# A change to a kernel

A Trainium2 kernel in raw Bass. Each change is traced through the code before it is run; then its result is given, and at the end why.

## The inputs

From the reference program:

~~~python
kernel_name = 'mk_vit_tower_d1_tok_img768_r4_505d01'
~~~

The reference program's inputs, by name, type and shape:

~~~text
x: float32 [32, 3, 96, 96]
L0_tok_stem_w: float32 [96, 3, 4, 4]
L0_tok_stem_b: float32 [96]
L0_tok_bn1_g: float32 [96]
L0_tok_bn1_b: float32 [96]
L0_tok_bn1_m: float32 [96]
L0_tok_bn1_v: float32 [96]
L0_tok_off_w: float32 [32, 96, 4, 4]
L0_tok_off_b: float32 [32]
L0_tok_dcn_w: float32 [192, 96, 4, 4]
L0_tok_dcn_b: float32 [192]
L0_tok_bn2_g: float32 [192]
L0_tok_bn2_b: float32 [192]
L0_tok_bn2_m: float32 [192]
L0_tok_bn2_v: float32 [192]
L0_attn_W_qkv: float32 [192, 576]
L0_attn_W_proj: float32 [192, 192]
L0_attn_b_proj: float32 [192]
L0_attn_gamma: float32 [192]
L0_attn_beta: float32 [192]
L0_attn_random_features: float32 [64, 16]
L0_ffn_Wg: float32 [3, 192]
L0_ffn_W1: float32 [3, 192, 768]
L0_ffn_b1: float32 [3, 768]
L0_ffn_W2: float32 [3, 768, 192]
L0_ffn_b2: float32 [3, 192]
~~~

## The kernel

This version passes the check below. Parts that the changes do not touch are left out, as marked.

~~~python
from contextlib import ExitStack
import numpy as np
import concourse.bass as bass
from concourse import mybir
F32 = mybir.dt.float32
I32 = mybir.dt.int32
ALU = mybir.AluOpType
ACT = mybir.ActivationFunctionType
AX = mybir.AxisListType
IMAGES, CIN, SIDE = 32, 3, 96
STRIDE = 4
C1, C2 = 96, 192
GRID = SIDE // STRIDE
OUT_SIDE = GRID // STRIDE
STEM_K = CIN * STRIDE * STRIDE
STEM_ROWS = 64 + STEM_K
TOK_IMG = OUT_SIDE * OUT_SIDE
TAPS = STRIDE * STRIDE
GROUP = 8
GROUPS = IMAGES // GROUP
SUB = GROUP // 2
ROWS = SUB * GRID
TOK = GROUP * TOK_IMG
SUBTOK = TOK // 2
COLS = TOK * TAPS // 128
FULL = TOK // 128
REST = TOK - 128 * FULL
BATCH = 4
BATCHES = COLS // BATCH
SLOTS = 6
CHUNKS = BATCH * C1 // 128
QUADS = TAPS // BATCH
CELL = 4 * C1
PIXEL = 2 * C1
PAD = GRID
HEADS, DH, M = 12, 16, 64
PAIRS = HEADS // 2
VW = DH + 1
EXPERTS, FF = 3, 768
FCH = FF // 128
TILES = ((0, 108), (108, 108), (216, 72))
TT = 108
ROWTILES = ((0, 128), (128, 128), (256, 32))
SPREAD = 128 * (FULL + 1)
ADDS = ((0, 0), (0, 1), (0, 2), (1, 2), (1, 1), (1, 0), (2, 2), (2, 0), (2, 1))
WIDE = 128
PART = C2 - WIDE
SLOPE = 0.01
EPS = 1e-5
def root_factors():
    lead = 0.27375925
    scale = lead ** 0.25
    factors = ((-0.90371225, 1.70764180), (-4.24306449, 5.26800198))
    return scale, *((b * scale, c * scale * scale) for b, c in factors)
ROOT = root_factors()
def tables():
# ... lines 57 to 61 left out
    py, px = tok % TOK_IMG // OUT_SIDE, tok % OUT_SIDE
# ... lines 63 to 71 left out
    spread_tok = np.concatenate([np.arange(TOK), np.tile(np.arange(128 * FULL, TOK), QUADS - 1)])
# ... lines 73 to 84 left out
def build(nc, a, out):
    a = dict(a)
    w = {n.split("_", 2)[2] if n.startswith("L0_") else n: ap for n, ap in a.items()}
    table = nc.dram_tensor("cells", (PAD + GROUP * GRID * GRID, PIXEL), F32, kind="Internal").ap()
    out_rows = out.rearrange("b t c -> (b t) c")
    with ExitStack() as ctx:
        def sb(name, shape, dt=F32):
            return ctx.enter_context(nc.sbuf_tensor(name, shape, dt))
        def sem(name):
            return ctx.enter_context(nc.semaphore(name))
# ... lines 95 to 144 left out
        QP_END = 3 * HEADS * M + PAIRS * TOK
# ... lines 146 to 180 left out
        HALF = GRID * C1
# ... lines 182 to 188 left out
        ps = [ctx.enter_context(nc.psum_tensor(f"bank{i}", [128, 512], F32)) for i in range(8)]
# ... lines 190 to 195 left out
        x_in, x_second, x_ready, xr_zeroed = sem("x_in"), sem("x_second"), sem("x_ready"), sem("xr_zeroed")
# ... lines 197 to 222 left out
        gate_chain, logit_chain, logit_ready, prob_exp = sem("gate_chain"), sem("logit_chain"), sem("logit_ready"), sem("prob_exp")
        up_mm, gelu_done, down_mm, y_added = sem("up_mm"), sem("gelu_done"), sem("down_mm"), sem("y_added")
        y_biased, stored = sem("y_biased"), sem("stored")
        edges, table_in = sem("edges"), sem("table_in")
        pool_turns, dve_turns = sem("pool_turns"), sem("dve_turns")
        IN_SBUF = 2
        RSQRT = 7
        MOMENTS = 7 + RSQRT
        def running(k):
            if k < IN_SBUF:
                return acc[:, k % 3, :, :, :]
            return ps[k % 2][:, 0:CHUNKS * 128].rearrange("p (i j c) -> p i j c", i=CHUNKS, j=BATCH)
        def ring_slot(k):
            return (k + 3) % SLOTS
        def slot_done(g, k):
            per = [ring_slot(i) for i in range(BATCHES)]
            return 16 * BATCH * (g * per.count(ring_slot(k)) + per[:k + 1].count(ring_slot(k)))
        EARLY = 3
        HALF_CELLS = PAD + (SUB * GRID - 1) * GRID
        DOWN_PLACES = (((7, 0), (4, 0), (4, 256)), ((7, 256), (4, 0), (4, 256)), ((7, 0), (4, 0), (6, 0)))
        def tile_of(k):
            return k // QUADS
        def tokens_out(t):
            return ps[3][:, C2 * t:C2 * (t + 1)] if t < FULL else ps[2][0:REST, 256:256 + C2]
        def down_out(e, t):
            bank, first = DOWN_PLACES[e][t]
            return ps[bank][:, first:first + C2]
        def lower(i):
            return slice(PART * i, PART * (i + 1))
        def up_bank(g, n):
            return ps[(5, 6, 0, 1)[n % 4]] if g == GROUPS - 1 else ps[5 + n % 2]
        def up_free(g, n):
            back = 4 if g == GROUPS - 1 else 2
            return n - back + 1
        def stem_bank(g, n):
            banks = ((2, 3, 4, 7), (4, 7), (7, 4, 3, 2), (0, 1, 2, 3))[g]
            return ps[banks[n % len(banks)]]
        def row_bank(g, u):
            return ps[u % (4 if g == 0 else 2)]
        def bn_done(g, n):
            return (n + 1) // 2 if g == 0 else 6 + 12 * (g - 1) + n
        def alone(g):
            return g in (1, 2)
        def later(g):
            return g > 0
        class Chain:
            def __init__(self, eng, s, g, per, n=0):
                self.eng, self.s, self.g, self.per, self.n = eng, s, g, per, n
            def add(self, ins):
                self.n += 1
                ins.then_inc(self.s, 1)
                return self.n
            def wait(self, n=None):
                self.eng.wait_ge(self.s, self.g * self.per + (self.n if n is None else n))
            def link(self, ins):
                self.add(ins)
                self.wait()
            def end(self):
                assert self.n == self.per, (self.n, self.per)
        def steps(step):
            for g in range(GROUPS):
                step(g, g > 0, g < GROUPS - 1)
        block = ctx.enter_context(nc.Block())
        @block.sync
        def _(sp):
            def load_images(g, s):
                second = (g, s) == (0, 1)
                if later(g):
                    sp.wait_ge(x_ready, 1 if (g, s) == (1, 0) else 2 * g + s)
                for b in range(SUB):
                    img = w["x"][bass.ds(g * GROUP + (SUB * s + b), 1)]
                    sp.dma_start((xs_second if second else xs)[GRID * b:GRID * (b + 1), :, :].rearrange("y (c k) x -> y c (k x)", c=CIN),
                                 img.rearrange("n c (y k) x -> (n y) c (k x)", k=STRIDE)).then_inc(x_second if second else x_in, 16)
            def store_cells(g):
                if later(g):
                    for k in range(BATCHES - SLOTS, BATCHES):
                        sp.wait_ge(gathered[ring_slot(k)], slot_done(g - 1, k))
                for s in range(2):
                    sp.wait_ge(ht_even, 6 * g + 3 * (s + 1))
                    sp.wait_ge(ht_odd, 6 * g + 3 * (s + 1))
                    for slot in range(2):
                        first = PAD + s * SUB * GRID * GRID - slot * GRID
                        dst = table[first:first + ROWS * GRID, slot * C1:(slot + 1) * C1]
                        sp.dma_start(dst.rearrange("(p x) c -> p x c", p=ROWS), ht[:, s, :, :]).then_inc(h_stored[s], 16)
            def store_out(g):
                sp.wait_ge(y_added, 9 * (g + 1))
                for t, (t0, n) in enumerate(ROWTILES):
                    if t == FULL:
                        sp.wait_ge(y_rest, g + 1)
                    sp.dma_start(out_rows[bass.ds(g * TOK + t0, n), :], y[0:n, t, :]).then_inc(stored, 16)
# ... lines 313 to 358 left out
            sp.dma_start(b_down[:, :, :], w["b2"].rearrange("e n -> (e n)").partition_broadcast(128)).then_inc(ld_ffn, 16)
            def step(g, has_last, has_next):
                if g == 2:
                    load_images(3, 0)
                    load_images(3, 1)
                if has_next:
                    store_cells(g + 1)
                if g == 0:
                    load_images(2, 0)
                    load_images(2, 1)
                if has_last:
                    store_out(g - 1)
            steps(step)
            store_out(GROUPS - 1)
            sp.wait_ge(stored, 16 * 3 * GROUPS + 1)
        @block.gpsimd
        def _(pool):
# ... lines 376 to 393 left out
            def pause(g, k):
                if g == 0 and k >= 2:
                    pool.wait_ge(first_corner, k - 1)
                elif g == 0:
# ... lines 398 to 412 left out
            def gather(g):
                pool.wait_ge(idx_ready, 2 * g + 1)
                pool.wait_ge(h_stored[0], 32 * (g + 1))
                for k in range(BATCHES):
                    pause(g, k)
                    if g == 1 and k == EARLY:
                        rearrange_rows(2, 0)
                    if g == 1 and k == EARLY + 2:
                        rearrange_rows(2, 1)
                    if k == EARLY:
# ... lines 423 to 441 left out
            gather(0)
            def step(g, has_last, has_next):
                if g == 2:
                    rearrange_rows(3, 0)
                    rearrange_rows(3, 1)
                if has_next:
                    gather(g + 1)
            steps(step)
        @block.tensor
        def _(pe):
            def stem_x(g, s, first=0, last=3):
                pe.wait_ge(x_ready, 2 * g + s + 1)
                for j in range(first, last):
                    u = 3 * s + j
                    if u >= 2:
                        pe.wait_ge(xt_evac, 6 * g + (u - 1))
                    for i in range(4):
                        mm = pe.transpose(ps[5 + u % 2][0:STEM_ROWS, ROWS * i:ROWS * (i + 1)], xr[:, s, 4 * j + i, :],
                                          ident[0:ROWS, 0:ROWS])
                    mm.then_inc(xt_mm, 1)
            def stem_products(g, s, first=0, last=6):
                for i in range(first, last):
                    n = 6 * s + i
                    pe.wait_ge(xt_evac, 6 * g + (3 * s + i // 2 + 1))
                    if n >= 4 and g == 0 and n % 2:
                        pe.wait_ge(bn_odd, (n - 3) // 2)
                    elif g == 1 and n >= 2:
                        pe.wait_ge(bn_evac, bn_done(g, n - 1))
                    elif n >= 4:
                        pe.wait_ge(bn_evac, bn_done(g, n - 3))
                    elif g == 1 and n == 0:
                        pe.wait_ge(idx_ready, 2)
                    elif g == 2 and n == 1:
                        pe.wait_ge(ln2_chain, 3)
                    elif g == 3 and n == 2:
                        pe.wait_ge(z_evac, 3 * g)
                    at = 64 * (i % 2)
                    pe.matmul(stem_bank(g, n)[0:C1, 0:4 * ROWS], w_stem[at:at + STEM_K, :],
                              xt[at:at + STEM_K, 4 * (i // 2):4 * (i // 2) + 4, :], start=True, stop=True).then_inc(stem_mm, 1)
            def stem_rows(g):
                for s in range(2):
                    for j in range(6):
                        u = 6 * s + j
                        pe.wait_ge(h_ready, 6 * g + (3 * s + j // 2 + 1))
                        if u < 2:
                            if later(g):
                                pe.wait_ge(combined, BATCH * BATCHES * g)
                        elif g == 0 and u < 4:
                            pe.wait_ge((bn_evac, bn_odd)[u % 2], 5)
                        elif g == 0:
                            pe.wait_ge((ht_even, ht_odd)[u % 2], u // 2 - 1)
                        else:
                            pe.wait_ge((ht_even, ht_odd)[u % 2], 6 * g + u // 2)
                        for i in range(4):
                            mm = pe.transpose(row_bank(g, u)[0:ROWS, C1 * i:C1 * (i + 1)], h[:, s, 4 * j + i, :],
                                              ident[0:C1, 0:C1])
                        mm.then_inc(ht_mm, 1)
                    if g == 0 and s == 0:
                        pe.wait_ge(nat_evac, 2)
                    if g >= 2 and s == 0:
                        pe.wait_ge(y_added, 9 * (g - 2) + 5)
                    for kw in range(STRIDE):
                        for kh in range(STRIDE):
                            rhs = bass.AP(h, s * GRID * ROWS + kw * ROWS + kh,
                                          [[2 * GRID * ROWS, C1], [STRIDE, SUB * OUT_SIDE], [STRIDE * ROWS, OUT_SIDE]])
                            mm = pe.matmul(ps[4][32 * kh:32 * kh + 32, SUBTOK * s:SUBTOK * (s + 1)],
                                           w_off[:, STRIDE * kh + kw, :], rhs,
                                           start=(kw == 0), stop=(kw == STRIDE - 1), skip_group_check=True)
                    mm.then_inc(off_mm, 1)
            def offsets_by_token(g):
                pe.wait_ge(part_ready, g + 1)
                for t in range(FULL):
                    pe.matmul(ps[4][:, TOK + 32 * t:TOK + 32 * t + 32], part[:, 128 * t:128 * t + 128],
                              fold[:, :].rearrange("p (j q x) -> p q j x", j=4, q=4),
                              start=True, stop=True, skip_group_check=True)
                for q in range(4):
                    mm = pe.matmul(ps[4][32 * q:32 * q + 32, TOK + 64:TOK + 72], part[:, 128 * FULL:TOK],
                                   fold[:, :].rearrange("p (j q x) -> p j q x", j=4, q=4)[:, :, q, :],
                                   start=True, stop=True, skip_group_check=True)
                mm.then_inc(off_tok, 1)
            def dcn_weights(u):
                if u == 0:
                    pe.wait_ge(dcn_scaled, 8)
                    pe.wait_ge(xt_evac, 6)
                    pe.wait_ge(nat_evac, 3)
                if u >= 3:
                    pe.wait_ge(w_dcn_evac, u - 2)
                for i in range(2):
                    n = 2 * u + i
                    for m in range(2):
                        mm = pe.transpose(ps[5 + u % 3][:, C2 * i + 96 * m:C2 * i + 96 * m + 96],
                                          dcn_perm[:, m, n // CHUNKS, 128 * (n % CHUNKS):128 * (n % CHUNKS) + 128], ident[0:96, 0:96])
                mm.then_inc(w_dcn_mm, 1)
            def dcn_bias():
                pe.wait_ge(w_dcn_evac, 4)
                pe.wait_ge(ones_ready, 1)
                for m in range(2):
                    mm = pe.transpose(ps[5][0:1, 96 * m:96 * m + 96], bn_bias[:, 1 + m:2 + m], ident[0:96, 0:96])
                mm.then_inc(w_dcn_mm, 1)
            def dcn_turn(g, k):
                n = BATCHES * g + k
                pe.wait_ge(combined, BATCH * (n + 1))
                if k >= 1:
                    pe.wait_ge(samp_evac, n)
                elif later(g):
                    pe.wait_ge(rt_copied, g)
                else:
                    pe.wait_ge(ht_even, 6)
                    pe.wait_ge(ht_odd, 6)
                for i in range(CHUNKS):
                    mm = pe.transpose(ps[2][:, 128 * i:128 * i + 128],
                                      acc[:, k % 3, i, :, :].rearrange("p j c -> p (j c)"), ident[:, :])
                mm.then_inc(samp_mm, 1)
            def dcn_products(g, k):
                n, t = BATCHES * g + k, tile_of(k)
                pe.wait_ge(samp_evac, n + 1)
                if k == 0 and later(g):
                    pe.wait_ge(logit_ready, g)
                if t < FULL:
                    for i in range(CHUNKS):
                        mm = pe.matmul(tokens_out(t), samp[:, n % 2, i, :], w_dcn[:, CHUNKS * (k % QUADS) + i, :],
                                       start=(k % QUADS == 0 and i == 0),
                                       stop=(k % QUADS == QUADS - 1 and i == CHUNKS - 1))
                else:
                    for i in range(CHUNKS):
                        for q in range(QUADS):
                            mm = pe.matmul(ps[2][32 * q:32 * q + 32, 0:C2], samp[:, n % 2, i, 32 * q:32 * q + 32],
                                           w_dcn[:, CHUNKS * q + i, :], start=(i == 0), stop=(i == CHUNKS - 1),
                                           skip_group_check=True)
                mm.then_inc(dcn_mm, 1)
            def fold_tokens(g):
                pe.wait_ge(parts_evac, g + 1)
                pe.matmul(tokens_out(FULL), fold[:, :], xn[:, FULL, :], start=True, stop=True).then_inc(rest_mm, 1)
            def fold_experts(g):
                pe.wait_ge(y_added, 9 * (g + 1))
                pe.matmul(ps[7][0:REST, 256:256 + C2], fold[:, :], y_parts[:, :], start=True, stop=True).then_inc(y_folded, 1)
            def last_pieces(g, k):
                if k == 0:
                    up(g, 0, 1)
                elif k == 1:
                    up(g, 0, 2)
                elif k == 2:
                    down(g, 0, 0)
                elif k == 3:
                    spread_gates(g)
                    up(g, 1, 0)
                elif k == 4:
                    down(g, 0, 1)
                elif k == 5:
                    down(g, 0, 2)
                elif k == 6:
                    up(g, 1, 1)
                elif k == 7 and g < GROUPS - 2:
                    up(g, 1, 2)
                elif k == 8 and g < GROUPS - 2:
                    down(g, 1, 2)
            def dcn(g, has_last, has_next):
                for k in range(BATCHES):
                    dcn_turn(g, k)
                    if has_last:
                        last_pieces(g - 1, k)
                    if g == 2 and k == BATCHES - 1:
                        stem_x(g + 1, 0, 0, 2)
                    if g == 0 and k < 6:
                        stem_x(1, k // 3, k % 3, k % 3 + 1)
                    dcn_products(g, k)
                    if g == 0 and k < 6:
                        stem_products(1, k // 3, 2 * (k % 3), 2 * (k % 3) + 2)
                if has_last and has_next:
                    down(g - 1, 1, 1)
                fold_tokens(g)
                if not has_next:
                    up(g - 1, 1, 2)
                    down(g - 1, 1, 2)
                    down(g - 1, 1, 1)
            def channels(g, src, ready, s, tiles):
                for t, (t0, n) in enumerate(tiles):
                    pe.wait_ge(ready, 3 * g + t + 1)
                    for m, (first, last) in enumerate(((0, WIDE), (WIDE, C2))):
                        mm = pe.transpose(ps[m][0:last - first, t0:t0 + n], src[0:n, t, first:last], ident[0:n, 0:n])
                mm.then_inc(s, 1)
            def query_key(g, q, has_next):
                for n in (2 * q, 2 * q + 1):
                    if n >= 3:
                        pe.wait_ge(q_copied, 6 * g + (n - 2))
                        pe.wait_ge(q_squared, 6 * g + (n - 2))
                    elif has_next and n < 2:
                        pe.wait_ge(bn_evac, bn_done(g + 1, 12))
                    elif has_next:
                        pe.wait_ge(idx_ready, 2 * g + 4)
                    elif n == 2:
                        pe.wait_ge(y_added, 9 * (g - 1) + 5)
                    pe.matmul(ps[2 + n % 3][:, 0:TOK], w_qk[:, n, :, :].rearrange("p d c -> p (d c)"),
                              lnT[:, 0, :], start=True, stop=False)
                if q == 0:
                    pe.wait_ge(t2_evac, 3 * (g + 1))
                for i in range(2):
                    pe.matmul(ps[2 + (2 * q + i) % 3][:, 0:TOK], w_qk_rest[lower(i), q, :, :].rearrange("p d c -> p (d c)"),
                              lnT[lower(i), 1, :], start=False, stop=True).then_inc(qk_mm, 1)
            def value(g, first, last):
                for t in range(first, last):
                    t0, n = TILES[t]
                    if t == 2:
                        pe.wait_ge(v_evac, 3 * g + 1)
                    pe.matmul(ps[t % 2][0:n, 0:C2], lnT[:, 0, t0:t0 + n], w_v[:, 0, :], start=True, stop=False)
                for t in range(first, last):
                    t0, n = TILES[t]
                    pe.matmul(ps[t % 2][0:n, 0:C2], lnT[lower(t % 2), 1, t0:t0 + n], w_v[lower(t % 2), 1, :],
                              start=False, stop=True).then_inc(v_mm, 1)
            def qkv(g, has_next):
                pe.wait_ge(t2_evac, 3 * g + 1)
                query_key(g, 0, has_next)
                value(g, 0, 2)
                query_key(g, 1, has_next)
                value(g, 2, 3)
                query_key(g, 2, has_next)
            def features(g):
                pe.wait_ge(v_evac, 3 * (g + 1))
                for u in range(12):
                    if u < 3:
                        pe.wait_ge(q_copied, 6 * g + (5 if u == 0 else 6))
                        pe.wait_ge(q_squared, 6 * g + (5 if u == 0 else 6))
                    if u >= 4:
                        pe.wait_ge(exp_done, 12 * g + (u - 3))
                    bank = ps[u % 4]
                    if u < 6:
                        t0, n = TILES[u // 2]
                        for j in ((0, 1) if u % 2 == 0 else (2,)):
                            mm = pe.matmul(bank[0:n, 256 * (j % 2):256 * (j % 2) + 256], qk[:, 3 + j, t0:t0 + n],
                                           w_feat[:, :], start=True, stop=True)
                    else:
                        p = u - 6
                        mm = pe.matmul(bank[:, 0:TOK], w_feat[:, 128 * (p % 2):128 * (p % 2) + 128], qk[:, p // 2, :],
                                       start=True, stop=True)
                    mm.then_inc(feat_mm, 1)
            def kv_sums(g):
                pe.wait_ge(exp_done, 12 * g + 10)
                for u in range(6):
                    t, b = u // 2, u % 2
                    n = TILES[t][1]
                    ni = n // TOK_IMG
                    if u >= 3:
                        pe.wait_ge(kv_lo, 6 * g + (u - 2))
                        pe.wait_ge(kv_hi, 6 * g + (u - 2))
                    for i in range(3):
                        p = 3 * b + i
                        mm = pe.matmul(ps[(4, 0, 1)[u % 3]][:, 102 * i:102 * i + 34 * ni], kp[0:n, t, 128 * p:128 * p + 128],
                                       mv[0:n, t, 0:ni, 34 * p:34 * p + 34], start=True, stop=True)
                    mm.then_inc(kv_mm, 1)
            def attend(g):
                pe.wait_ge(exp_done, 12 * (g + 1))
                for u in range(6):
                    t, b = u // 2, u % 2
                    t0, n = TILES[t]
                    ni = n // TOK_IMG
                    pe.wait_ge(kv_lo, 6 * g + (u + 1))
                    pe.wait_ge(kv_hi, 6 * g + (u + 1))
                    if u >= 2:
                        pe.wait_ge(o_evac, 6 * g + (u - 1))
                    for i in range(3):
                        p = 3 * b + i
                        mm = pe.matmul(ps[2 + b][0:n, 102 * i:102 * i + 34 * ni], qp[:, p, t0:t0 + n],
                                       kv[:, t, p, 0:ni, :], start=True, stop=True)
                    mm.then_inc(out_mm, 1)
            def project(g):
                pe.wait_ge(t3_evac, 3 * g + 1)
                for tiles in ((0, 1), (2,)):
                    for t in tiles:
                        t0, n = ROWTILES[t]
                        pe.matmul(ps[2 + t][0:n, 0:C2], lnT[:, 0, t0:t0 + n], w_proj[:, 0, :], start=True, stop=False)
                    pe.wait_ge(t3_evac, 3 * (g + 1))
                    for t in tiles:
                        t0, n = ROWTILES[t]
                        pe.matmul(ps[2 + t][0:n, 0:C2], lnT[lower(t % 2), 1, t0:t0 + n], w_proj[lower(t % 2), 1, :],
                                  start=False, stop=True).then_inc(proj_mm, 1)
            def route(g):
                for m in range(2):
                    for t, (t0, n) in enumerate(ROWTILES):
                        mm = pe.matmul(ps[2][0:96, GROUP * m:GROUP * (m + 1)], xf[0:n, t, 96 * m:96 * m + 96], img[0:n, t, :],
                                       start=(t == 0), stop=(t == 2))
                mm.then_inc(rt_mm, 1)
            def logits(g):
                pe.wait_ge(rt_copied, g + 1)
                for kt in range(2):
                    mm = pe.matmul(ps[3][0:GROUP, 0:EXPERTS], xbar[:, kt, :], w_gate[:, kt, :], start=(kt == 0), stop=(kt == 1))
                mm.then_inc(logit_mm, 1)
            def spread_gates(g):
                pe.wait_ge(chosen_ready, g + 1)
                for t in range(FULL + 1):
                    mm = pe.matmul(ps[4][:, 4 * t:4 * t + 3], spread[0:GROUP, 128 * t:128 * t + 128], chosen[:, :], start=True, stop=True)
                mm.then_inc(spread_mm, 1)
            def up_wide(g, e, q):
                for f in (2 * q, 2 * q + 1):
                    n = FCH * e + f
                    if n == 0:
                        pe.wait_ge(t4_evac, 3 * g + 1)
                    elif n == 1 and later(g):
                        pe.wait_ge(y_added, 9 * (g - 1) + 7)
                    elif up_free(g, n) > 0:
                        pe.wait_ge(gelu_done, 18 * g + up_free(g, n))
                    pe.matmul(up_bank(g, n)[:, 0:TOK], w_up[:, e, 128 * f:128 * f + 128], xfT[:, 0, :], start=True, stop=False)
            def up_rest(g, e, q):
                if e == 0 and q == 0:
                    pe.wait_ge(t4_evac, 3 * (g + 1))
                for i in range(2):
                    pe.matmul(up_bank(g, FCH * e + 2 * q + i)[:, 0:TOK], w_up_rest[lower(i), e, q, :], xfT[lower(i), 1, :],
                              start=False, stop=True).then_inc(up_mm, 1)
            def up(g, e, q):
                up_wide(g, e, q)
                up_rest(g, e, q)
            def down(g, e, t):
                t0, n = ROWTILES[t]
                pe.wait_ge(gelu_done, 18 * g + 6 * (e + 1))
                if e == 0 and t == 1:
                    pe.wait_ge(gates_ready, g + 1)
                if e == 0 and t == 0 and later(g):
                    pe.wait_ge(y_rest, g)
                if e == 1:
                    pe.wait_ge(y_added, 9 * g + 3)
                if e == 2 and t == 1:
                    pe.wait_ge(y_added, 9 * g + 5)
                for f in range(FCH):
                    if t < FULL:
                        mm = pe.matmul(down_out(e, t), hid[:, e % 2, f, t0:t0 + n],
                                       w_down[:, e, f, :], start=(f == 0), stop=(f == FCH - 1))
                    else:
                        q = f % 4
                        mm = pe.matmul(down_out(e, t)[32 * q:32 * q + 32, :], hid[:, e % 2, f, t0:t0 + n],
                                       w_down[:, e, f, :], start=(f < 4), stop=(f + 4 >= FCH), skip_group_check=True)
                mm.then_inc(down_mm, 1)
            pe.wait_ge(ld_stem, 48)
            pe.wait_ge(zeroed, 2)
            pe.wait_ge(ld_bn, 16 * 10)
            pe.transpose(ps[5][0:96, 192:207], bn_nat[:, :], ident[0:15, 0:15])
            pe.transpose(ps[5][0:STEM_ROWS, 0:96], stem_nat[:, :], ident[0:96, 0:96]).then_inc(nat_mm, 1)
            pe.wait_ge(xr_zeroed, 1)
            pe.wait_ge(nat_evac, 1)
            pe.wait_ge(bn_chain, 1)
            stem_x(0, 0)
            stem_products(0, 0, 0, 4)
            stem_x(0, 1, 0, 2)
            stem_products(0, 0, 4, 6)
            stem_x(0, 1, 2, 3)
            stem_products(0, 1)
            pe.wait_ge(ld_small, 16 * 7)
            pe.wait_ge(xt_evac, 6)
            for k in range(TAPS):
                mm = pe.transpose(ps[6][0:C1, 32 * k:32 * k + 32],
                                  off_nat.rearrange("o (c k) -> o c k", k=TAPS)[:, :, k], ident[0:32, 0:32])
            mm.then_inc(nat_mm, 1)
            pe.wait_ge(ld_nat, 16 * 6)
            pe.wait_ge(bn_odd, 6)
            for kt in range(2):
                pe.transpose(ps[7][0:96, 4 * kt:4 * kt + 3], gate_nat[:, 96 * kt:96 * kt + 96], ident[0:3, 0:3])
            pe.transpose(ps[7][:, 32:32 + EXPERTS * FCH], bup_nat[:, :], ident[0:18, 0:18])
            pe.transpose(ps[7][0:64, 64:128], feat_nat[:, :, :].rearrange("m h d -> m (h d)"),
                         ident[0:64, 0:64]).then_inc(nat_mm, 1)
            stem_rows(0)
            offsets_by_token(0)
            for u in range(6):
                dcn_weights(u)
            dcn_bias()
            pe.wait_ge(w_dcn_evac, 7)
            pe.matmul(ps[7][:, 0:C2], ones, bias2, start=True, stop=True).then_inc(w_dcn_mm, 1)
            pe.wait_ge(w_dcn_evac, 8)
            def step(g, has_last, has_next):
                if has_last:
                    logits(g - 1)
                if g >= 2:
                    fold_experts(g - 2)
                dcn(g, has_last, has_next)
                if not has_last:
                    pe.wait_ge(ld_attn, 16 * 15)
                    pe.wait_ge(ld_img, 32)
                    pe.wait_ge(feat_ready, 1)
                if g == 2:
                    stem_x(g + 1, 0, 2, 3)
                    stem_products(g + 1, 0, 0, 4)
                    stem_x(g + 1, 1, 0, 2)
                    stem_products(g + 1, 0, 4, 6)
                    stem_x(g + 1, 1, 2, 3)
                    stem_products(g + 1, 1)
                    pe.wait_ge(bn_evac, bn_done(g + 1, 12))
                if has_next:
                    stem_rows(g + 1)
                    pe.wait_ge(ht_even, 6 * (g + 2))
                    pe.wait_ge(ht_odd, 6 * (g + 2))
                channels(g, xn, xn_ready, t2_mm, ROWTILES)
                if has_next:
                    offsets_by_token(g + 1)
                qkv(g, has_next)
                features(g)
                kv_sums(g)
                attend(g)
                if has_last:
                    up_wide(g - 1, 2, 0)
                channels(g, xa, xa_ready, t3_mm, TILES)
                if has_last:
                    up_rest(g - 1, 2, 0)
                project(g)
                if g == 0:
                    for s in range(2):
                        stem_x(2, s)
                        stem_products(2, s)
                if has_last:
                    up(g - 1, 2, 1)
                    down(g - 1, 1, 0)
                    up(g - 1, 2, 2)
                    down(g - 1, 2, 2)
                    down(g - 1, 2, 0)
                channels(g, xf, xf_ready, t4_mm, ROWTILES)
                if g == 0:
                    pe.wait_ge(bn_evac, bn_done(2, 12))
                if not has_last:
                    pe.wait_ge(ld_ffn, 16 * 13)
                if has_last:
                    down(g - 1, 2, 1)
                route(g)
                up(g, 0, 0)
            steps(step)
            g = GROUPS - 1
            logits(g)
            fold_experts(g - 1)
            up(g, 0, 1)
            up(g, 0, 2)
            up(g, 1, 0)
            up(g, 1, 1)
            spread_gates(g)
            for u, (e, t) in enumerate(ADDS):
                if u == 0:
                    up(g, 1, 2)
                elif e == 1:
                    up(g, 2, u % 3)
                down(g, e, t)
            fold_experts(g)
        @block.scalar
        def _(act):
            def stem_xt(g, s=1):
                act.wait_ge(stem_mm, 12 * g + 6 * s)
                for j in range(3):
                    act.wait_ge(xt_mm, 6 * g + 3 * s + j + 1)
                    act.activation(xt[:, 4 * j:4 * j + 4, :], ps[5 + (3 * s + j) % 2][0:STEM_ROWS, 0:4 * ROWS],
                                   ACT.Copy).then_inc(xt_evac, 1)
            def stem_bn(g, s):
                if later(g):
                    act.wait_ge(off_mm, 2 * (g - 1) + (s + 1))
                for i in range(0, 6, 2 if g == 0 else 1):
                    n = 6 * s + i
                    act.wait_ge(stem_mm, 12 * g + n + 1)
                    first = 8 * (i // 2) + i % 2
                    act.activation(h[:, s, first:first + 7:2, :], stem_bank(g, n)[0:C1, 0:4 * ROWS], ACT.Identity,
                                   bias=bn_bias[:, 0:1], scale=bn_scale[:, 0:1]).then_inc(bn_evac, 1)
            def stem_ht(g):
                for s in range(2):
                    for j in range(0, 6, 1 if alone(g) else 2):
                        act.wait_ge(ht_mm, 12 * g + 6 * s + j + 1)
                        act.activation(ht[:, s, 4 * j:4 * j + 4, :], row_bank(g, 6 * s + j)[0:ROWS, 0:4 * C1],
                                       ACT.Copy).then_inc((ht_even, ht_odd)[j % 2], 1)
                        if g == 0:
                            scale_dcn(3 * s + j // 2)
            def stem_turned(i):
                act.wait_ge(stem_mm, 12 + 6 * (i // 3))
                act.wait_ge(xt_mm, 6 + i + 1)
                j = i % 3
                act.activation(xt[:, 4 * j:4 * j + 4, :], ps[5 + i % 2][0:STEM_ROWS, 0:4 * ROWS], ACT.Copy).then_inc(xt_evac, 1)
            def stem_scaled(i):
                half, j = i // 3, i % 3
                act.wait_ge(off_mm, half + 1)
                for n in (6 * half + 2 * j, 6 * half + 2 * j + 1):
                    act.wait_ge(stem_mm, 12 + n + 1)
                    first = 8 * j + n % 2
                    act.activation(h[:, half, first:first + 7:2, :], stem_bank(1, n)[0:C1, 0:4 * ROWS], ACT.Identity,
                                   bias=bn_bias[:, 0:1], scale=bn_scale[:, 0:1]).then_inc(bn_evac, 1)
            def first_corners(g, k):
                act.wait_ge(gathered[ring_slot(k)], slot_done(g, k))
                if k >= IN_SBUF + 2:
                    act.wait_ge(combined, BATCH * (BATCHES * g + k - 1))
                elif k >= IN_SBUF:
                    act.wait_ge(ht_odd, 6)
                elif later(g):
                    act.wait_ge(samp_mm, BATCHES * g)
                for j in range(BATCH):
                    ins = act.activation(running(k)[:, :, j, :], ring[:, ring_slot(k), j, 0:C1].rearrange("p (i c) -> p i c", c=32),
                                         ACT.Copy, scale=corner[:, BATCH * k + j, 0, 0:1])
                ins.then_inc(first_corner, 1)
            def samp_copy(g, k):
                n = BATCHES * g + k
                act.wait_ge(samp_mm, n + 1)
                if n >= 2:
                    act.wait_ge(dcn_mm, n - 1)
                act.activation(samp[:, n % 2, :, :], ps[2][:, 0:CHUNKS * 128].rearrange("p (i t) -> p i t", i=CHUNKS),
                               ACT.Copy).then_inc(samp_evac, 1)
            def scale_dcn(i):
                m, q = i // QUADS, i % QUADS
                act.wait_ge(ld_dcn, 16)
                src = dcn_nat[:, m, :].rearrange("o (i c j q) -> o q i j c", i=CHUNKS, c=32, j=BATCH)[:, q, :, :, :]
                act.activation(dcn_perm[:, m, q, :].rearrange("o (i j c) -> o i j c", i=CHUNKS, j=BATCH), src, ACT.Copy,
                               scale=bn_scale[:, 1 + m:2 + m]).then_inc(dcn_scaled, 1)
            def dcn_weights(u):
                act.wait_ge(w_dcn_mm, u + 1)
                act.activation(w_dcn[:, 2 * u:2 * u + 2, :], ps[5 + u % 3][:, 0:2 * C2].rearrange("p (n c) -> p n c", n=2),
                               ACT.Copy).then_inc(w_dcn_evac, 1)
            def combine_start(g):
                act.wait_ge(idx_ready, 2 * g + 2)
                for k in range(IN_SBUF):
                    first_corners(g, k)
            def last_pieces(g, k):
                if k == 0:
                    gelus(g, 0, 2, 2)
                elif k == 1:
                    gelus(g, 0, 4, 2)
                elif k == 3:
                    gelus(g, 1, 0, 2)
                elif k == 6:
                    gelus(g, 1, 2, 2)
                elif k == 7 and g < GROUPS - 2:
                    gelus(g, 1, 4, 2)
            def combine(g, has_last):
                if later(g):
                    act.wait_ge(out_mm, 6 * g)
                for k in range(IN_SBUF, IN_SBUF + 2):
                    first_corners(g, k)
                for k in range(BATCHES):
                    if IN_SBUF <= k < BATCHES - 2:
                        first_corners(g, k + 2)
                    samp_copy(g, k)
                    if has_last and k == 0:
                        prob_exps(g - 1)
                    if has_last:
                        last_pieces(g - 1, k)
                act.wait_ge(dcn_mm, BATCHES * (g + 1))
                act.activation(xn[:, FULL, :], ps[2][:, 0:C2], ACT.Copy).then_inc(parts_evac, 1)
                if g == GROUPS - 1:
                    gelus(g - 1, 1, 4, 2)
            def combine_first():
                for k in range(BATCHES):
                    if IN_SBUF <= k + 1 < BATCHES:
                        first_corners(0, k + 1)
                    if 1 <= k <= 6:
                        stem_scaled(k - 1)
                    samp_copy(0, k)
                    if k < 6:
                        stem_turned(k)
                act.wait_ge(dcn_mm, BATCHES)
                act.activation(xn[:, FULL, :], ps[2][:, 0:C2], ACT.Copy).then_inc(parts_evac, 1)
            def copy_banks(g, s, dst, done):
                act.wait_ge(s, g + 1)
                act.activation(dst[:, 0, :], ps[0][:, 0:TOK], ACT.Copy).then_inc(done, 1)
                for i in range(2):
                    act.activation(dst[lower(i), 1, :], ps[1][0:PART, 0:TOK], ACT.Copy).then_inc(done, 1)
            def squares(g):
                for n in range(6):
                    act.wait_ge(qk_mm, 6 * g + n + 1)
                    act.activation(qk[64:128, n, :], ps[2 + n % 3][64:128, 0:TOK], ACT.Square).then_inc(q_squared, 1)
            def exps(g):
                for u in range(12):
                    act.wait_ge(feat_mm, 12 * g + u + 1)
                    bank = ps[u % 4]
                    if u < 6:
                        n = TILES[u // 2][1]
                        w0, w1 = (0, 512) if u % 2 == 0 else (512, 768)
                        act.activation(kp[0:n, u // 2, w0:w1], bank[0:n, 0:w1 - w0], ACT.Exp).then_inc(exp_done, 1)
                    else:
                        act.activation(qp[:, u - 6, :], bank[:, 0:TOK], ACT.Exp).then_inc(exp_done, 1)
            def kv_high(g):
                for u in range(6):
                    t, b = u // 2, u % 2
                    ni = TILES[t][1] // TOK_IMG
                    act.wait_ge(kv_mm, 6 * g + u + 1)
                    src = ps[(4, 0, 1)[u % 3]][64:128, 0:306].rearrange("f (p i c) -> f p i c", p=3, i=3)
                    act.activation(kv[64:128, t, 3 * b:3 * b + 3, 0:ni, VW:2 * VW], src[:, :, 0:ni, VW:2 * VW],
                                   ACT.Copy).then_inc(kv_hi, 1)
            def outputs_first(g):
                for u in range(6):
                    t, b = u // 2, u % 2
                    n = TILES[t][1]
                    act.wait_ge(out_mm, 6 * g + u + 1)
                    src = ps[2 + b][0:n, 0:306].rearrange("t (p i c) -> t p i c", p=3, i=3)
                    act.activation(o[0:n, t, 3 * b:3 * b + 3, :], src[:, :, 0, :], ACT.Copy,
                                   scale=own[0:n, 0:1]).then_inc(o_first, 1)
            def gelus(g, e, start=0, count=FCH):
                if e >= 2:
                    act.wait_ge(down_mm, 9 * g + 3 * (e - 1))
                for f in range(start, start + count):
                    n = FCH * e + f
                    act.wait_ge(up_mm, 18 * g + n + 1)
                    act.activation(hid[:, e % 2, f, :], up_bank(g, n)[:, 0:TOK], ACT.Gelu,
                                   bias=b_up[:, n:n + 1]).then_inc(gelu_done, 1)
            def prob_exps(g):
                act.wait_ge(logit_ready, g + 1)
                act.activation(prob[:, :], logit[:, :], ACT.Exp).then_inc(prob_exp, 1)
# ... lines 1033 to 1059 left out
            combine_start(0)
            def step(g, has_last, has_next):
                if has_last:
                    gelus(g - 1, 0, 0, 2)
                if g == 0:
                    combine_first()
                else:
                    combine(g, has_last)
                if g == 2:
                    stem_bn(g + 1, 0)
                    stem_xt(g + 1)
                    stem_bn(g + 1, 1)
                if has_next:
                    stem_ht(g + 1)
                copy_banks(g, t2_mm, lnT, t2_evac)
# ... lines 1075 to 1078 left out
                copy_banks(g, t3_mm, lnT, t3_evac)
                if has_last:
                    gelus(g - 1, 2)
                if has_next:
                    combine_start(g + 1)
                if g == 0:
# ... lines 1085 to 1088 left out
            steps(step)
            gelus(GROUPS - 1, 0)
            prob_exps(GROUPS - 1)
            for e in range(1, EXPERTS):
                gelus(GROUPS - 1, e)
        @block.vector
        def _(dve):
            def rsqrt(chain, dst, x, ti, tt):
                scale, (b1, c1), (b2, c2) = ROOT
                q = ti.bitcast(F32)
                chain.link(dve.tensor_scalar(dst.bitcast(I32), x.bitcast(I32), -0.5, float(0x5F376000), ALU.mult, ALU.add))
                chain.link(dve.scalar_tensor_tensor(tt, x, scale, dst, ALU.mult, ALU.mult))
                chain.link(dve.tensor_tensor(tt, tt, dst, ALU.mult))
                chain.add(dve.scalar_tensor_tensor(q, tt, b1, tt, ALU.add, ALU.mult))
                chain.link(dve.scalar_tensor_tensor(x, tt, b2, tt, ALU.add, ALU.mult))
                chain.link(dve.scalar_tensor_tensor(x, x, c2, dst, ALU.add, ALU.mult))
                chain.link(dve.scalar_tensor_tensor(dst, q, c1, x, ALU.add, ALU.mult))
            def stem_xt(g, s=0):
                dve.wait_ge(stem_mm, 12 * g + 6 * s)
                for j in range(3):
                    u = 3 * s + j
                    dve.wait_ge(xt_mm, 6 * g + u + 1)
                    dve.tensor_copy(xt[:, 4 * j:4 * j + 4, :], ps[5 + u % 2][0:STEM_ROWS, 0:4 * ROWS]).then_inc(xt_evac, 1)
            def stem_bn_odd(s):
                for i in range(1, 6, 2):
                    n = 6 * s + i
                    dve.wait_ge(stem_mm, n + 1)
                    first = 8 * (i // 2) + 1
                    dve.tensor_scalar(h[:, s, first:first + 7:2, :],
                                      stem_bank(0, n)[0:C1, 0:4 * ROWS].rearrange("c (x r) -> c x r", x=4),
                                      bn_scale[:, 0:1], bn_bias[:, 0:1], ALU.mult, ALU.add).then_inc(bn_odd, 1)
            def leaky(g, s, first=0, last=3):
                for j in range(first, last):
                    dve.wait_ge(bn_evac, bn_done(g, 6 * s + 2 * (j + 1)))
                    if g == 0:
                        dve.wait_ge(bn_odd, 3 * s + j + 1)
                    part_h = h[:, s, 8 * j:8 * j + 8, :]
                    dve.scalar_tensor_tensor(part_h, part_h, SLOPE, part_h, ALU.mult, ALU.max).then_inc(h_ready, 1)
            def stem_ht(g, s, first=1, last=6):
                for j in range(first, last, 2):
                    dve.wait_ge(ht_mm, 12 * g + 6 * s + j + 1)
                    dve.tensor_copy(ht[:, s, 4 * j:4 * j + 4, :], row_bank(g, 6 * s + j)[0:ROWS, 0:4 * C1]).then_inc(ht_odd, 1)
            def part_copy(g):
                dve.wait_ge(off_mm, 2 * (g + 1))
                dve.tensor_scalar(part[:, :], ps[4][:, 0:TOK], offb[:, 0:1], None, ALU.add).then_inc(part_ready, 1)
# ... lines 1134 to 1154 left out
            def combine(g, first, last):
                chain = Chain(dve, comb_chain, g, 2 * BATCH * BATCHES, 2 * BATCH * first)
                for k in range(first, last):
                    dve.wait_ge(first_corner, BATCHES * g + k + 1)
                    for c in range(1, 4):
                        for j in range(BATCH):
                            if c > 1:
                                chain.wait(2 * BATCH * k + BATCH * (c - 2) + j + 1)
                            if c == 3 and j == 0 and (k > 2 or k == 2 and later(g)):
                                dve.wait_ge(samp_mm, BATCHES * g + (k - 2))
                            part_sum = running(k)[:, :, j, :]
# ... lines 1166 to 1186 left out
            def moments(chain, src):
                for t, (t0, n) in enumerate(ROWTILES):
                    chain.add(dve.bn_stats(stats[0:n, t, :], src[0:n, t, :]))
                chain.wait()
                dve.sem_inc(dve_turns, 1)
                for t, (t0, n) in enumerate(ROWTILES):
                    chain.add(dve.bn_aggr(mvar[0:n, t, :], stats[0:n, t, :]))
                chain.wait()
                chain.link(dve.tensor_scalar(rs_x[:, :], mvar[:, :, 1], EPS, None, ALU.add))
                rsqrt(chain, rstd[:, :], rs_x[:, :], rs_i[:, :], rs_t[:, :])
            def norm(t, n, dst, src):
                return dve.tensor_scalar(dst[0:n, t, :], src[0:n, t, :], mvar[0:n, t, 0:1], rstd[0:n, t:t + 1],
                                         ALU.subtract, ALU.mult)
            def norm_in(g):
                chain = Chain(dve, ln_chain, g, MOMENTS)
                dve.wait_ge(h2_ready, 3 * (g + 1))
                moments(chain, h2)
                for t, (t0, n) in enumerate(ROWTILES):
                    norm(t, n, xn, h2).then_inc(xn_ready, 1)
                dve.wait_ge(xn_ready, 3 * (g + 1))
                chain.end()
            def q_copies(g, first, last):
                for n in range(first, last):
                    dve.wait_ge(qk_mm, 6 * g + n + 1)
                    dve.tensor_copy(qk[0:64, n, :], ps[2 + n % 3][0:64, 0:TOK]).then_inc(q_copied, 1)
            def values(g, first, last):
                for t in range(first, last):
                    n = TILES[t][1]
                    dve.wait_ge(v_mm, 3 * g + t + 1)
                    for i in range(n // TOK_IMG):
                        dst = mv[0:n, t, i, :].rearrange("t (h c) -> t h c", c=VW)[:, :, 0:DH]
                        ins = dve.tensor_scalar(dst, ps[t % 2][0:n, 0:C2].rearrange("t (h c) -> t h c", c=DH),
                                                own[0:n, i:i + 1], None, ALU.mult)
                    ins.then_inc(v_evac, 1)
            def add_biases(g):
                dve.wait_ge(t2_mm, g + 1)
                for t, (t0, n) in enumerate(ROWTILES):
                    dve.tensor_tensor(h2[0:n, t, :], h2[0:n, t, :], beta[0:n, :], ALU.add)
                for t, (t0, n) in enumerate(ROWTILES):
                    ins = dve.tensor_tensor(xn[0:n, t, :], xn[0:n, t, :], b_proj[0:n, :], ALU.add)
                ins.then_inc(xn_biased, 1)
            def kv_low(g):
                for u in range(6):
                    t, b = u // 2, u % 2
                    ni = TILES[t][1] // TOK_IMG
                    dve.wait_ge(kv_mm, 6 * g + u + 1)
                    src = ps[(4, 0, 1)[u % 3]][0:64, 0:306].rearrange("f (p i c) -> f p i c", p=3, i=3)
                    dve.tensor_copy(kv[0:64, t, 3 * b:3 * b + 3, 0:ni, 0:VW], src[:, :, 0:ni, 0:VW]).then_inc(kv_lo, 1)
# ... lines 1235 to 1278 left out
            def gate_copy(g):
                dve.wait_ge(rt_mm, g + 1)
                dve.tensor_copy(xbar[:, :, :], ps[2][0:96, 0:2 * GROUP].rearrange("c (m i) -> c m i", m=2)).then_inc(rt_copied, 1)
            def gate_logits(g):
                chain = Chain(dve, logit_chain, g, 2)
                dve.wait_ge(logit_mm, g + 1)
                chain.link(dve.tensor_copy(logit[:, :], ps[3][0:GROUP, 0:EXPERTS]))
                chain.link(dve.tensor_reduce(rmax[:, :], logit[:, :], AX.X, ALU.max))
                dve.tensor_scalar(logit[:, :], logit[:, :], rmax[:, 0:1], None, ALU.subtract).then_inc(logit_ready, 1)
                chain.end()
# ... lines 1289 to 1301 left out
            def gates_copy(g):
                dve.wait_ge(spread_mm, g + 1)
                for t in range(FULL + 1):
                    ins = dve.tensor_copy(gates[:, t, :], ps[4][:, 4 * t:4 * t + 3])
                ins.then_inc(gates_ready, 1)
                dve.wait_ge(gates_ready, g + 1)
# ... lines 1308 to 1337 left out
            def rest_sum(g):
                dve.wait_ge(y_folded, g + 1)
                dve.tensor_tensor(y[0:REST, FULL, :], ps[7][0:REST, 256:256 + C2], y[0:REST, FULL, :], ALU.add).then_inc(y_rest, 1)
# ... lines 1341 to 1377 left out
            ins.then_inc(feat_ready, 1)
            def step(g, has_last, has_next):
                if has_last:
                    gate_logits(g - 1)
                    if g >= 2:
# ... lines 1383 to 1402 left out
                dcn_tokens(g, range(FULL, FULL + 1))
                if not has_last:
                    dve.wait_ge(ld_attn, 16 * 15)
                norm_in(g)
# ... lines 1407 to 1413 left out
                if g == 2:
                    stem_ht(g + 1, 1)
                if has_next:
                    part_copy(g + 1)
                    sample_points(g + 1)
# ... lines 1419 to 1426 left out
                norms_out(g)
                if has_next:
                    combine(g + 1, 0, 1)
                if has_last:
                    add_experts(g - 1, 5, 9)
                gate_copy(g)
                if has_next:
                    combine(g + 1, 1, 2)
                if not has_last:
                    dve.wait_ge(ld_ffn, 16 * 13)
            dve.wait_ge(table_in, 1)
            combine(0, 0, 2)
            steps(step)
            gate_logits(GROUPS - 1)
            rest_sum(GROUPS - 2)
            gate(GROUPS - 1)
            gates_copy(GROUPS - 1)
            add_experts(GROUPS - 1, 0, 3)
            add_experts(GROUPS - 1, 3, 5)
            add_experts(GROUPS - 1, 5, 9)
            rest_sum(GROUPS - 1)
_INS = ["x", "L0_tok_stem_w", "L0_tok_stem_b", "L0_tok_bn1_g", "L0_tok_bn1_b", "L0_tok_bn1_m", "L0_tok_bn1_v",
        "L0_tok_off_w", "L0_tok_off_b", "L0_tok_dcn_w", "L0_tok_dcn_b", "L0_tok_bn2_g", "L0_tok_bn2_b", "L0_tok_bn2_m",
        "L0_tok_bn2_v", "L0_attn_W_qkv", "L0_attn_W_proj", "L0_attn_b_proj", "L0_attn_gamma", "L0_attn_beta",
        "L0_attn_random_features", "L0_ffn_Wg", "L0_ffn_W1", "L0_ffn_b1", "L0_ffn_W2", "L0_ffn_b2"]
def kernel(**inputs):
# ... lines 1453 to 1458 left out
    for name in _INS:
        x = _np.ascontiguousarray(inputs[name])
        arrays[f"in_{name}_dram"] = x
        aps[name] = nc.dram_tensor(f"in_{name}_dram", x.shape, _mybir.dt.from_np(x.dtype), kind="ExternalInput").ap()
    for name, x in tables().items():
        arrays[f"table_{name}_dram"] = x
        aps[name] = nc.dram_tensor(f"table_{name}_dram", x.shape, _mybir.dt.from_np(x.dtype), kind="ExternalInput").ap()
    out = nc.dram_tensor("out_0_dram", (IMAGES, TOK_IMG, C2), _mybir.dt.float32, kind="ExternalOutput").ap()
# ... lines 1467 to 1470 left out
~~~

## The check

Each version is built for the chip and then run in the instruction-level simulator with its race detector on. The run must end, and the outputs must be finite and agree with the reference within bounds. A version can fail by a data race, a semaphore race, a deadlock, NaN or inf, wrong values, a read of memory that it has not written, or a refusal by the build. The simulator fills memory that was never written with NaN and refuses most reads of bytes that still belong to an earlier tile.

## Change 1, to the kernel above

~~~diff
--- before.py
+++ after.py
@@ -593,7 +593,7 @@
                     up(g, 1, 1)
                 elif k == 7 and g < GROUPS - 2:
                     up(g, 1, 2)
-                elif k == 8 and g < GROUPS - 2:
+                elif k == 8 and g == 0:
                     down(g, 1, 2)
             def dcn(g, has_last, has_next):
                 for k in range(BATCHES):
@@ -601,14 +601,17 @@
                     if has_last:
                         last_pieces(g - 1, k)
                     if g == 2 and k == BATCHES - 1:
+                        pe.wait_ge(gelu_done, 18 * (g - 1) + 12)
                         stem_x(g + 1, 0, 0, 2)
                     if g == 0 and k < 6:
                         stem_x(1, k // 3, k % 3, k % 3 + 1)
                     dcn_products(g, k)
                     if g == 0 and k < 6:
                         stem_products(1, k // 3, 2 * (k % 3), 2 * (k % 3) + 2)
-                if has_last and has_next:
+                if g == 1:
                     down(g - 1, 1, 1)
+                if g == 2:
+                    stem_x(g + 1, 0, 2, 3)
                 fold_tokens(g)
                 if not has_next:
                     up(g - 1, 1, 2)
@@ -815,9 +818,12 @@
                     pe.wait_ge(ld_img, 32)
                     pe.wait_ge(feat_ready, 1)
                 if g == 2:
-                    stem_x(g + 1, 0, 2, 3)
-                    stem_products(g + 1, 0, 0, 4)
+                    stem_products(g + 1, 0, 0, 2)
+                    down(g - 1, 1, 2)
+                    down(g - 1, 1, 1)
+                    stem_products(g + 1, 0, 2, 4)
                     stem_x(g + 1, 1, 0, 2)
+                    down(g - 1, 1, 0)
                     stem_products(g + 1, 0, 4, 6)
                     stem_x(g + 1, 1, 2, 3)
                     stem_products(g + 1, 1)
@@ -845,7 +851,8 @@
                         stem_products(2, s)
                 if has_last:
                     up(g - 1, 2, 1)
-                    down(g - 1, 1, 0)
+                    if g != 2:
+                        down(g - 1, 1, 0)
                     up(g - 1, 2, 2)
                     down(g - 1, 2, 2)
                     down(g - 1, 2, 0)
~~~

### Trace

1. The hunks, all in the TensorE stream.
- Hunk 1: `last_pieces` issues `down(g, 1, 2)` at k == 8 only for g == 0; group 1 loses it there (bank 4, columns 256:448, `down_mm`).
- Hunk 2a: new `pe.wait_ge(gelu_done, 18 * (g - 1) + 12)` = 30 before `stem_x(3, 0, 0, 2)` (banks 5, 6).
- Hunk 2b: `down(g - 1, 1, 1)` after the loop now only for g == 1; for g == 2 `stem_x(3, 0, 2, 3)` (u = 2, bank 5, `xt_evac`, `xt_mm`) stands before `fold_tokens(2)`.
- Hunk 3: in step g == 2 the order becomes products 0..1, `down(1,1,2)`, `down(1,1,1)`, products 2..3, `stem_x(3,1,0,2)`, `down(1,1,0)`, products 4..5. Banks 0 to 7; `stem_mm`, `down_mm`, `y_added`.
- Hunk 4: the later `down(g - 1, 1, 0)` (bank 7, columns 256:448) is skipped for g == 2.

2. Constants. TOK = 288, COLS = 36, BATCHES = 9, QUADS = 4, FULL = 2, GROUPS = 4. Only step g = 2 changes. Steps 1 and 3 issue the same instructions as before: g == 1 had `has_last and has_next`, and g == 3 uses the `not has_next` branch.

3. Order of `down_mm`. `ADDS` runs (1,2), (1,1), (1,0), (2,2), (2,0), (2,1). New order for group 1: (1,2), (1,1), (1,0) in hunk 3, then (2,2), (2,0), (2,1) later in the step. Each is issued once, at values 13, 14, 15, then 16 to 18. `gelus(1, 2)` waits `down_mm >= 9 + 3` = 12, and counts are unchanged. The Trainium skill, "PSUM — Partial Sum Buffer", states that matmuls start and complete in program order, so each value still names the same down product.

4. Hunk 2a: is the new wait satisfiable, and what did it replace? The old `down(1,1,2)` at k = 8 carried `gelu_done >= 18 + 12` = 30 ahead of `stem_x`, which writes banks 5 and 6 that `up_bank(1, 10)` and `up_bank(1, 11)` use. The new wait restores the value 30 at the same place. ScalarE issues `gelus(1, 1, 4, 2)` at k = 7, needing `up_mm >= 29, 30`, raised by `up(1,1,2)` at PE k = 7. The wait is met and the bank reuse is covered.

The other wait that left with it is `y_added >= 9 + 3` = 12. Between k = 8 and the new place PE writes banks 5, 6, 2, 0 and 1. The e = 0 adds read banks 7 and 4 by `DOWN_PLACES[0]`, so none of those writes depended on that wait.

5. Hunk 2b: `stem_x(3, 0, 2, 3)` waits `xt_evac >= 18 + 1` = 19 before `fold_tokens(2)`. Who raises 19? ScalarE's printed step issues only `stem_xt(g + 1)` with s = 1, so the s = 0 copies belong to VectorE's `stem_xt(3)` with s = 0. Its call sits in the left-out part of the VectorE step.

Is there a cycle? VectorE needs `fold_tokens` (`rest_mm`) for `dcn_tokens(g, range(FULL, FULL + 1))`, which is printed directly after the left-out lines 1383 to 1402. If `stem_xt(3)` were issued after that call, PE would wait for value 19 while VectorE waited for `rest_mm`. If it is issued before that call, VectorE waits inside `stem_xt` for `xt_mm >= 21`, which PE now gives earlier. The place of the call is not shown, so this cannot be closed from the page.

Bank 5 itself: u = 2 rewrites what u = 0 wrote, and the wait at 19 follows the copy of u = 0.

6. Hunk 3, products 0 and 1: `stem_bank(3, n)` gives banks 0, 1. They wait `xt_evac >= 19`. Before, `stem_x` u = 2 preceded them, and it still does. Banks 0 and 1 held `running(8)` and `running(7)`; `dcn_turn(2, 8)` waited `combined >= 4 * 27`, so those reads were done.

7. `down(1,1,2)` and `down(1,1,1)` write bank 4, columns 256:448 and 0:192. Both wait `y_added >= 12`, after the e = 0 adds from bank 4; the gate copy was ordered by `gates_ready` in `down(1,0,1)`. They now come after `stem_x` u = 2 and products 0..1. If VectorE issued `add_experts(1, 3, 5)` before `stem_xt(3)`, it would wait `down_mm` 14 while PE waited `xt_evac` 19. Those lines of step and add_experts are not shown. The next bank 4 writer is `stem_rows(3)`, behind `y_added >= 9 * 1 + 5` = 14, unchanged.

Do the two downs collide with the add of (1,2), which reads bank 4 while (1,1) writes it? In the passing code no wait on `y_added` 13 separates them either, and step g = 3 issues the pair back to back; the deciding wait lies in `add_down`, which is not shown. The distance shrank but no printed wait was removed.

8. `down(1,1,0)` moved earlier. It writes `ps[7][:, 256:448]`. Earlier users of those columns: `fold_experts(0)` at the start of step 2 writes `ps[7][0:32, 256:448]`, read by `rest_sum(0)`, which raises `y_rest` to 1. `down(1,0,0)` at k = 2 waits `y_rest >= g` = 1. That precedes the moved down on PE, so the read is finished. The add of (0,0) reads bank 7 columns 0:192 and is covered by `y_added >= 12`.

The operand `hid[:, 1, ...]` is complete at `gelu_done >= 30`. Its next writer is `gelus(2, 1, ...)` in step 3, and an earlier read only widens that gap.

Is bank 7 used between the new place and its add (`y_added` 15)? `stem_bank(3, n)` uses banks 0 to 3, `stem_rows(3)` uses 0, 1, 4, and attention uses 0 to 4. At g == 2 no `stem_products(2, s)` runs. `down(1,2,0)` writes bank 7 columns 0:192 later; before the change it followed `down(1,1,0)` more closely than now. The add in `add_experts(1, 5, 9)` waits on `down_mm` at values that keep their meaning by step 3.

9. Products 2..5. n = 2 waits `z_evac >= 9` before writing bank 2, and `xt_evac >= 20`; n = 4 waits `bn_evac >= bn_done(3, 1)` and `xt_evac >= 21`. `stem_x(3,1,0,2)` waits `xt_evac` 20 and 21. Their relative order is as before, with `stem_mm` values 37 to 48 unchanged. ScalarE's `stem_bn(3, 0)` depends on `stem_mm` only, and the inserted downs wait on values 30 and 12 already reached or independent of ScalarE's later work.

10. Weighing. No printed line shows a lost guard: value 30 is restored, `down_mm` keeps the `ADDS` order, and shapes and operands are unchanged. The riskiest new access is the early write of `down(1,1,0)` into bank 7, closed by `pe.wait_ge(y_rest, g)` in `down(1,0,0)` and `y_added >= 12`. The remaining doubt is a deadlock through the unseen VectorE order of `stem_xt(3)` against `add_experts(1, 3, 5)` and `dcn_tokens`, which the printed lines neither show nor exclude. On the printed code the forecast is a pass, with deadlock as the second candidate.

Verdict before the run: it passes the check (chance of passing: 57 in 100).

### Result

The version passed the check. It also gave the right result on a Trainium2 chip.

## Why change 1 passed

A near version failed with a data race:

~~~text
PsumBankConflict: PSUM bank conflict (core 0): PE WRITE(bank5) and the earlier Activation READ(bank5) both use PSUM bank 5, partitions 0-31, and nothing orders them: the earlier instruction is Activation instruction #357 and engine PE is only synchronized with Activation instructions through #356.
Prior Instruction I-3813 : ACT Activation wait:S[up_mm]>=29 out=[dt.float32@hid_set+2880:[[3456, 128], [1, 288]]] in=[dt.float32@bank5_set:[[512, 128], [1, 288]], dt.float32@b_up_set+10:[[18, 128], [1, 1]], 1, 0] func=ActivationFunctionType.Gelu  update:S[gelu_done]++1
[cut]
~~~

From that version to this one:

~~~diff
--- before.py
+++ after.py
@@ -602,4 +602,5 @@
                         last_pieces(g - 1, k)
                     if g == 2 and k == BATCHES - 1:
+                        pe.wait_ge(gelu_done, 18 * (g - 1) + 12)
                         stem_x(g + 1, 0, 0, 2)
                     if g == 0 and k < 6:
~~~

The exposed place is `stem_x(g + 1, 0, 0, 2)` at g == 2, k == 8. Its transposes write `ps[5 + u % 2]`, banks 5 and 6, which are `up_bank(1, 10)` and `up_bank(1, 11)`, read by `gelus(1, 1, 4, 2)`. In the passing kernel `down(1, 1, 2)` stood just ahead, and its wait `gelu_done >= 18 * g + 6 * (e + 1)` = 30 ordered those reads. The change moves that call later and restores the value with `pe.wait_ge(gelu_done, 18 * (g - 1) + 12)` = 30.

The near version lacks only that line. Its message names I-3813, a Gelu waiting `up_mm>=29`, reading bank 5 with `b_up_set+10` and writing `hid_set+2880` = 10 × 288: n = 10 of group 1. The PE instruction is cut; it is likely the u = 0 transpose. PE's last wait on ScalarE there is `samp_evac` 26 in `dcn_turn(2, 8)`, raised by `samp_copy(2, 7)`, issued directly before this Gelu, which fits #356 against #357.

The rule comes from the message and from the Trainium skill, "PSUM — Partial Sum Buffer": two engines in one bank and quadrant must be ordered, or, if they access it at once, the chip reports a collision and reads can return wrong data. The near version on a chip: not run.

The trace in hindsight. Step 4 decided it: the guard at 30 over banks 5 and 6 is the line whose absence failed the near version. Step 10 ranked the bank 7 write as riskiest instead.

Step 9 is false in "`stem_bn(3, 0)` depends on `stem_mm` only": it first waits `off_mm >= 2 * (g - 1) + (s + 1)` = 5, already raised by `stem_rows(2)`.

Steps 5, 7 and 8 rested on left-out lines (the VectorE call of `stem_xt(3)`, `dcn_tokens`, `add_experts`, and the `add_down` that step 7 names but no printed line shows). The run ended with no race reported, which settles for the check the deadlock doubts of steps 5 and 7 and the bank 4 doubt of step 7.

To carry over. When a call is moved later in an engine's stream, list the waits inside it and check which following instructions relied on them for reuse of a PSUM bank. Here the `gelu_done` wait of `down` also guarded the `stem_x` writes to banks 5 and 6.
